# A change to a kernel

A Trainium2 kernel in raw Bass. Each change is traced through the code before it is run; then its result is given, and at the end why.

## The inputs

From the reference program:

~~~python
kernel_name = 'mk_perceiver_d1_seqx_r4_8b0b00'
~~~

The reference program's inputs, by name, type and shape:

~~~text
x: float32 [128, 32, 256]
ctx_1024: float32 [128, 257, 256]
mask_BxSxS2_ff0: float32 [128, 32, 257]
L0_xattn_Wq: float32 [256, 256]
L0_xattn_bq: float32 [256]
L0_xattn_Wk: float32 [256, 256]
L0_xattn_bk: float32 [256]
L0_xattn_Wv: float32 [256, 256]
L0_xattn_bv: float32 [256]
L0_xattn_Wo: float32 [256, 256]
L0_xattn_bo: float32 [256]
L0_attn_W_in: float32 [784, 256]
L0_attn_conv_w: float32 [768, 4]
L0_attn_conv_b: float32 [768]
L0_attn_A_param: float32 [16]
L0_attn_dt_bias: float32 [16]
L0_attn_W_out: float32 [256, 256]
L0_ffn_w_router: float32 [8, 256]
L0_ffn_w_gate: float32 [8, 256, 704]
L0_ffn_w_up: float32 [8, 256, 704]
L0_ffn_w_down: float32 [8, 704, 256]
~~~

## The kernel

This version passes the check below. Parts that the changes do not touch are left out, as marked.

~~~python
import concourse.bass as bass
from concourse import mybir
from contextlib import ExitStack
F32 = mybir.dt.float32
F32R = mybir.dt.float32r
I32 = mybir.dt.int32
U32 = mybir.dt.uint32
ALU = mybir.AluOpType
ACT = mybir.ActivationFunctionType
AX = mybir.AxisListType
P = 128
B, Q, S, D = 128, 32, 257, 256
H, HD = 16, 16
E, F, TOPK = 8, 704, 2
NH = D // P
# ... lines 16 to 18 left out
TOK = B * Q
HG = P // Q
NG = H // HG
# ... lines 22 to 25 left out
NC = 3 * D // P
EPS = 1e-5
FC = (F + P - 1) // P
# ... lines 29 to 36 stand in the diff
TCOL = (E + 1) * TPE
ATANH = [2 * k + 1 for k in range(7, 0, -1)]
PARAMS = dict(wq=NH * D, wk=NH * D, wv=NH * D, wo=NH * D, wdt=NH * H, wout=NH * D,
              wrt=NH * E, bq=NH, bk=NH, bv=NH, bo=D, convw=NC * KC, convb=NC, apar=H, dtb=H)
CONSTS = dict(ident=P, sel=Q, hm=HG, dm=HG, er=D, ep=D, trib=P, tris=P, ones=P, gt=Q, le=Q,
              bm8=P // HD, iota8=E, tok=2 * TOPK, nhalf=1, eps=1)
def columns(widths):
    at, out = 0, {}
# ... lines 45 to 49 left out
CCOL, NCON = columns(CONSTS)
def held(eng, met, *waits):
    for _, value in waits:
        if not isinstance(value, int):
            eng.compute_val(value)
    eng.wait_ge(*met)
    for sem, value in waits:
        at_least(eng, sem, value)
def at_least(eng, sem, value):
    if not isinstance(value, int) or value > 0:
        eng.wait_ge(sem, value)
def perceiver(nc, xd, ctxd, ctxl, maskd, pard, wxbcd, cond, padd, wgd, wud, wdd, outd):
    zbuf = nc.dram_tensor("zbuf", (TOK, D), F32).ap()
    table = nc.dram_tensor("slot_table", (P * TCOL, 4), I32).ap()
    d_high = nc.dram_tensor("d_high", (P, E * FC * D), F32).ap()
    d_low = nc.dram_tensor("d_low", (P, E * FC * D), F32).ap()
    keep = ExitStack()
    with keep:
        con = keep.enter_context(nc.sbuf_tensor("con", [P, NCON], F32))
        wg = keep.enter_context(nc.sbuf_tensor("wg", [P, E, NH, F], F32))
        wu = keep.enter_context(nc.sbuf_tensor("wu", [P, E, NH, F], F32))
        wd = keep.enter_context(nc.sbuf_tensor("wd", [P, E, FC, D], F32R))
# ... lines 72 to 78 stand in the diff
        wd_in = keep.enter_context(nc.semaphore("wd_in"))
        def cst(name):
            a, b = CCOL[name]
            return con[:, a:b]
        attend(nc, xd, ctxd, ctxl, maskd, pard, wxbcd, cond, padd, wgd, wud, wdd, d_high, d_low, zbuf, table, outd, con, cst, wg, wu, wd,
               par, tab, info, tab_in, info_done, w_in, wd_in)
        spare = [par[:, TCOL * 4:], con[:, CCOL["er"][0]:CCOL["tris"][1]]]
# ... lines 86 to 88 left out
def attend(nc, xd, ctxd, ctxl, maskd, pard, wxbcd, cond, padd, wgd, wud, wdd, d_high, d_low, zbuf, table, outd, con, cst, wg, wu, wd,
           par, tab, info, tab_in, info_done, w_in, wd_in):
    own = ExitStack()
    with own:
        def sb(name, shape, dt=F32):
            return own.enter_context(nc.sbuf_tensor(name, shape, dt))
        def ps(name):
            return own.enter_context(nc.psum_tensor(name, [P, 512], F32))
        def sem(name):
# ... lines 98 to 106 stand in the diff
        def halves(name):
            return prm(name).rearrange("p (a n) -> p a n", a=NH)
        wq, wk, wv, wo = (halves(n) for n in ("wq", "wk", "wv", "wo"))
        wdt, wout, wrt = (halves(n) for n in ("wdt", "wout", "wrt"))
        ident, ones = cst("ident"), cst("ones")
        room = wd[:, :, :, :].rearrange("p e c d -> p (e c d)").bitcast(F32)
        used = [0]
        def part(n):
            used[0] += n
            assert used[0] <= E * FC * D
            return room[:, used[0] - n:used[0]]
# ... lines 118 to 139 left out
        raw, raw_hi, raw_lo = part(PIECE), part(PIECE), part(PIECE)
        xt, z1 = part(D), part(D)
# ... lines 142 to 158 left out
        spare = wg[:, :, :, :].rearrange("p e c n -> p (e c n)")
        cut = [0]
# ... lines 161 to 175 left out
        SC = [ps(f"sc{r}") for r in range(NG)]
        PT = ps("pt")
        M = ps("m")
# ... lines 179 to 209 left out
        ynT_ready, ynT_done, y_ready, x2_done = sem("ynT_ready"), sem("ynT_done"), sem("y_ready"), sem("x2_done")
# ... lines 211 to 215 left out
        ranked, rank_done, gate_sum, whole, col_done, row_a, row_b = (
            sem("ranked"), sem("rank_done"), sem("gate_sum"), sem("whole"), sem("col_done"), sem("row_a"), sem("row_b"))
        pay_done, chosen_done = sem("pay_done"), sem("chosen_done")
# ... lines 219 to 225 stand in the diff
            for i in range(4):
                tile(i)
            with eng.Fori(4, NT - 3) as i:
# ... lines 229 to 242 left out
        def _(sp):
            def load_ctx(i, b):
                if not (isinstance(i, int) and i == 0):
                    sp.wait_ge(lo_done, 4 * i + b - 3)
                sp.dma_start(ctx[:, b:b + 1], ctxd[:, bass.ds(4 * i + b, 1), :, :]).then_inc(ctx_in[b], 16)
# ... lines 248 to 254 left out
            def load_x(i):
                if not (isinstance(i, int) and i == 0):
                    sp.wait_ge(z1_done, i)
                sp.dma_start(xt[:, :], xd[bass.ds(P * i, P), :]).then_inc(xt_in, 16)
            def load_residual(j):
                if not (isinstance(j, int) and j == 0):
                    sp.wait_ge(x1_done, j)
                sp.dma_start(xr[:, :], xd[bass.ds(P * j, P), :]).then_inc(xr_in, 16)
            def store_z3(j):
                sp.wait_ge(z3_done, j + 1)
                sp.dma_start(outd[bass.ds(P * j, P), :], x2[:, :]).then_inc(x2_out, 16)
                sp.dma_start(zbuf[bass.ds(P * j, P), :], z3[:, :]).then_inc(z3_out, 16)
# ... lines 267 to 335 left out
        def _(pe):
            def mm(out, lhsT, rhs, start=True, stop=True):
                return nc.tensor.matmul(out, lhsT, rhs, start=start, stop=stop)
# ... lines 339 to 348 left out
            def project_k(i, b):
                n = 4 * i + b
                pe.wait_ge(lo_done, n + 1)
                hi, lo = ctx_hi[:, b % 2], ctx_lo[:, b % 2]
# ... lines 353 to 361 left out
            def project_v(i, b):
                n = 4 * i + b
                hi, lo = ctx_hi[:, b % 2], ctx_lo[:, b % 2]
# ... lines 365 to 593 left out
            turn_z1(1)
            steps(pe, tile)
# ... lines 596 to 603 stand in the diff
            def copy(out, in_, **kw):
                return nc.scalar.activation(out, in_, ACT.Copy, **kw)
# ... lines 606 to 639 left out
            def take2(dst, ready, done, j):
                act.wait_ge(ready, j + 1)
                copy(dst[:, :, :], M2).then_inc(done, 1)
            def take_z1T(i):
                take2(z1T, z1T_ready, z1T_done, i)
            def keep(j):
# ... lines 646 to 648 left out
            def decays(j):
                act.wait_ge(cum_ready, j + 1)
                at_least(act, rn_done, j)
                nc.scalar.activation(dtv[:, 6, :], M[:, 0:H], ACT.Exp).then_inc(ep_done, 1)
                nc.scalar.activation(dtv[:, 7, :], M[:, 0:H], ACT.Exp, scale=-1.0).then_inc(en_done, 1)
# ... lines 654 to 732 left out
        def _(dve):
# ... lines 734 to 814 left out
            def link(ins, j, k):
                ins.then_inc(soft, 1)
                dve.wait_ge(soft, NSOFT * j + k)
# ... lines 818 to 878 left out
            def select_index(j):
                held(dve, (init, 2), (top_done, j + 1))
                V.max_index(mi[:, :], lg[:, 1, :], lg[:, 0, :]).then_inc(index_done, 1)
                V.tensor_tensor(sv[:, 0, 0:1], lg[:, 1, 1:2], lg[:, 1, 0:1], ALU.subtract).then_inc(diff_done, 1)
            def select_number(j):
                dve.wait_ge(index_done, j + 1)
                V.tensor_copy(sv[:, 2, :], mi[:, 0:TOPK]).then_inc(expert_done, 1)
            def select_one_hot(j):
                dve.wait_ge(expert_done, j + 1)
                V.tensor_tensor(oh[:, :, :], cst("iota8").unsqueeze(1).broadcast_to([P, TOPK, E]),
                                sv[:, 2, :].unsqueeze(2).broadcast_to([P, TOPK, E]), ALU.is_equal).then_inc(oh_done, 1)
            def select_both(j):
                dve.wait_ge(oh_done, j + 1)
                at_least(dve, chosen_done, j + 1)
                V.tensor_tensor(lg[:, 2, :], oh[:, 0, :], oh[:, 1, :], ALU.add).then_inc(mm_done, 1)
            def take_ranks(j):
# ... lines 895 to 897 left out
                V.tensor_tensor(chosen[:, :], chosen[:, :], lg[:, 2, :], ALU.add).then_inc(chosen_done, 1)
            def place(j):
                gate = pay[:, :, 2:3].bitcast(F32).rearrange("p k c -> p (k c)")
                dve.wait_ge(ranked, j + 1)
                V.tensor_reduce(sv[:, 3, :], ohr[:, :, :], AX.X, ALU.add).then_inc(rank_done, 1)
                dve.wait_ge(gate_e, j + 1)
                V.tensor_scalar(sv[:, 4, 0:1], sv[:, 1, 0:1], 1.0, None, ALU.add).then_inc(gate_sum, 1)
                dve.wait_ge(rank_done, j + 1)
                V.tensor_copy(ri[:, 0, :], sv[:, 3, :]).then_inc(whole, 1)
                V.tensor_scalar(sv[:, 5, :], sv[:, 3, :], float(TCOL), None, ALU.mult).then_inc(row_a, 1)
# ... lines 908 to 917 left out
                V.tensor_copy(pay[:, :, 0:2], tokf[:, :].rearrange("p (k c) -> p k c", k=TOPK)).then_inc(pay_done, 1)
                dve.wait_ge(pay_done, 5 * j + 2)
                V.tensor_tensor(gate[:, 1:2], gate[:, 0:1], sv[:, 1, 0:1], ALU.mult).then_inc(pay_done, 1)
                V.tensor_scalar(tokf[:, :], tokf[:, :], float(P), None, ALU.add).then_inc(pay_done, 1)
                dve.wait_ge(col_done, j + 1)
                dve.wait_ge(row_b, j + 1)
                V.scalar_tensor_tensor(ri[:, 2, :], ri[:, 1, :], 1.0 - P * TCOL, sv[:, 6, :], ALU.mult, ALU.add
# ... lines 925 to 950 stand in the diff
                    k[0] += 1
                    ins.then_inc(ssd_dve, 1)
                    dve.wait_ge(ssd_dve, k[0])
                dve.wait_ge(ssd_pe, 1)
                link(V.memset(xp[:, :, 0:KC - 1], 0.0))
                link(V.tensor_copy(xp[:, :, KC - 1:], M[:, 0:NC * Q].rearrange("p (c l) -> p c l", c=NC)))
# ... lines 957 to 1082 left out
        def _(pool):
            G = nc.gpsimd
# ... lines 1085 to 1130 left out
            def piece_low(k):
                pool.wait_ge(raw_high, k + 1)
                at_least(pool, raw_out, 32 * k)
                G.tensor_tensor(raw_lo.bitcast(F32R), raw, raw_hi, ALU.subtract).then_inc(raw_low, 1)
# ... lines 1135 to 1172 left out
def experts(nc, zbuf, outd, cst, spare, wg, wu, wd, d_low, tab, info, tab_in, info_done, w_in, wd_in):
    own = ExitStack()
    with own:
        def sb(name, shape, dt=F32):
            return own.enter_context(nc.sbuf_tensor(name, shape, dt))
# ... lines 1178 to 1218 stand in the diff
            body(2, 0)
            with eng.Fori(3, NSLOT - 2, 2) as t:
                body(t, 1)
                body(t + 1, 0)
            body(NSLOT - 2, 1)
# ... lines 1224 to 1237 stand in the diff
            with sp.Fori(3, NSLOT, 2) as t:
                load_low(t, 1)
                load_low(t + 1, 0)
        @block.tensor
# ... lines 1242 to 1266 stand in the diff
                    for c in range(NH):
                        last = product(bank[:, f, 0:FH], [z[:, s, c, :] for z in zT],
# ... lines 1269 to 1294 stand in the diff
                    turn_z(t + 1, 1 - s)
# ... lines 1296 to 1337 stand in the diff
                if not last:
                    split_gate(t + 1, 1 - s)
                silu(t)
                if not last:
                    take_z(t + 1, 1 - s)
                    split_up(t + 1)
                if not first:
# ... lines 1345 to 1353 stand in the diff
        @block.vector
        def _(dve):
# ... lines 1356 to 1382 stand in the diff
                if not last:
                    split_gate(t + 1, 1 - s)
                    take_z(t + 1, 1 - s)
                gate_up(t)
# ... lines 1387 to 1425 stand in the diff
            with pool.Fori(3, NSLOT - 2, 2) as t:
                body(t, 1)
# ... lines 1428 to 1436 stand in the diff
    from concourse.bass_utils import run_bass_kernel_spmd as run
    a = {k: np.asarray(v) for k, v in inputs.items()}
    def rows(w):
        return np.ascontiguousarray(w.reshape(-1, P, w.shape[1]).transpose(1, 0, 2)).reshape(P, -1)
# ... lines 1441 to 1460 left out
    con = np.concatenate([const[n].astype(f32) for n in CONSTS], axis=1)
# ... lines 1462 to 1470 left out
    arrays = dict(x=a["x"].reshape(TOK, D), ctx=ctxT, ctx_last=ctxT[:, :, :, LAST].transpose(0, 2, 1),
                  mask=a["mask_BxSxS2_ff0"], par=par, wxbc=rows(w_in[:, :3 * D]).reshape(P, NH, 3 * D),
                  con=con, pad=pad.reshape(P, -1),
                  wg=cols(a["L0_ffn_w_gate"]), wu=cols(a["L0_ffn_w_up"]), wd=cols(down))
# ... lines 1475 to 1481 left out
~~~

## The check

Each version is built for the chip and then run in the instruction-level simulator with its race detector on. The run must end, and the outputs must be finite and agree with the reference within bounds. A version can fail by a data race, a semaphore race, a deadlock, NaN or inf, wrong values, a read of memory that it has not written, or a refusal by the build. The simulator fills memory that was never written with NaN and refuses most reads of bytes that still belong to an earlier tile. The race detector takes semaphore waits and drains, with what follows from them, as order. Queue order serves between TensorE's matmuls and transposes, except in the row-tile case below; on another engine it does not order a compute instruction's write after an earlier compute instruction's read, whatever the distance. It also counts as data races, when nothing orders them, two engines on one PSUM bank and 32-partition quadrant, reads included; two matmuls from different row tiles of one tiling mode into one bank and quadrant; and two Pool instructions in which different Q7 cores both read or both write the same 16 partitions, the cores being counted from each operand's start partition. A wait on an engine's compute instruction covers its earlier compute instructions. Most reads of SBUF or PSUM bytes last written under another tensor's name are refused, padding included.

## Change 1, to the kernel above

~~~diff
--- before.py
+++ after.py
@@ -29,8 +29,10 @@
 FL = F - (FC - 1) * P
 DV = 4
 FH = F // 2
-NSLOT = (TOK * TOPK + E * (P - 1)) // P
-assert NSLOT % 2 == 1
+NPAIR = (TOK * TOPK // P - E) // 2
+NSLOT = (TOK * TOPK + E * (P - 1)) // P - 2 * NPAIR
+NTILE = NPAIR + NSLOT
+assert NSLOT % 2 == 1 and NPAIR % 2 == 0 and NTILE <= P and 2 * FL == P
 PIECE = 2 * D
 PIECES = E * FC * D // PIECE
 TPE = TOK // P
@@ -72,7 +74,7 @@
         par = keep.enter_context(nc.sbuf_tensor("par", [P, NPAR], F32))
         tab = par[:, 0:TCOL * 4].bitcast(I32).rearrange("p (n c) -> p n c", c=4)
         assert TCOL * 4 <= 3 * NH * D
-        info = keep.enter_context(nc.sbuf_tensor("info", [P, 2, NSLOT + 1], I32))
+        info = keep.enter_context(nc.sbuf_tensor("info", [P, 2, NTILE + 1], I32))
         tab_in = keep.enter_context(nc.semaphore("tab_in"))
         info_done = keep.enter_context(nc.semaphore("info_done"))
         w_in = keep.enter_context(nc.semaphore("w_in"))
@@ -98,9 +100,15 @@
             return own.enter_context(nc.semaphore(name))
         chosen = sb("chosen", [P, E])
         cnt = sb("cnt", [P, 2, E])
-        cnti = sb("cnti", [P, E], I32)
-        past = sb("past", [P, 2, E])
-        tl = sb("tl", [P, 5])
+        cnti = sb("cnti", [P, 2, E], I32)
+        cum = sb("cum", [P, 2, E])
+        most = sb("most", [P, E + 1])
+        taken = sb("taken", [P, E + 1])
+        rest = sb("rest", [P, E])
+        jump = sb("jump", [P, 3, E])
+        past = sb("past", [P, 4, E])
+        base = sb("base", [P, 1])
+        tl = sb("tl", [P, 8])
         def prm(name):
             a, b = PCOL[name]
             return par[:, a:b]
@@ -219,7 +227,7 @@
         ssd_pe, ssd_act, ssd_dve = sem("ssd_pe"), sem("ssd_act"), sem("ssd_dve")
         init, soft_sum, soft_max = sem("init"), sem("soft_sum"), sem("soft_max")
         NSOFT = len(ATANH) + 6
-        PLAN = 10
+        PLAN = 25
         cnt_ready, plan, plan_ready = sem("cnt_ready"), sem("plan"), sem("plan_ready")
         block = own.enter_context(nc.Block(no_gpsimd_drain=True))
         def steps(eng, tile):
@@ -596,8 +604,8 @@
             pe.wait_ge(chosen_done, NT + 1)
             mm(M[:, 0:E], ones, chosen[:, :]).then_inc(cnt_ready, 1)
             pe.wait_ge(plan, PLAN)
-            for k in range(2):
-                last = mm(M[0:1, (k + 1) * P:(k + 2) * P], tl[:, 3 + k:4 + k], ident)
+            for k in range(4):
+                last = mm(SC[0][0:1, k * P:(k + 1) * P], tl[:, 4 + k:5 + k], ident)
             last.then_inc(plan_ready, 1)
         @block.scalar
         def _(act):
@@ -925,26 +933,44 @@
                                        ).then_inc(pay_done, 1)
             def plan_tiles():
                 k = [0]
-                def link(ins):
+                def step(ins, then=0):
                     k[0] += 1
                     ins.then_inc(plan, 1)
-                    if k[0] < PLAN:
-                        dve.wait_ge(plan, k[0])
+                    if then:
+                        dve.wait_ge(plan, then)
                 number = cst("tok")[:, 0:1]
+                tiles_e, pairs_e = cnt[:, 0, :], cnt[:, 1, :]
+                step(V.memset(most[:, 0:1], 0.0))
+                step(V.memset(taken[:, E:E + 1], 0.0))
                 dve.wait_ge(cnt_ready, 1)
-                link(V.tensor_scalar(cnti[:, :], M[:, 0:E], float(P - 1), None, ALU.add))
-                link(V.tensor_scalar(cnti[:, :], cnti[:, :], P.bit_length() - 1, None, ALU.logical_shift_right))
-                link(V.tensor_copy(cnt[:, 0, :], cnti[:, :]))
-                link(V.tensor_tensor_scan(cnt[:, 1, :], ones[:, 0:E], cnt[:, 0, :], 0.0, ALU.mult, ALU.add))
-                link(V.tensor_scalar(past[:, 0, :], cnt[:, 1, :], number, None, ALU.is_le))
-                link(V.tensor_tensor(past[:, 1, :], past[:, 0, :], cnt[:, 0, :], ALU.mult))
-                link(V.tensor_reduce(tl[:, 0:2], past[:, :, :], AX.X, ALU.add))
-                link(V.tensor_tensor(tl[:, 2:3], number, tl[:, 1:2], ALU.subtract))
-                link(V.scalar_tensor_tensor(tl[:, 3:4], tl[:, 0:1], float(TPE), tl[:, 2:3], ALU.mult, ALU.add))
-                link(V.tensor_scalar(tl[:, 4:5], tl[:, 0:1], float(E - 1), None, ALU.min))
+                step(V.tensor_scalar(cnti[:, 0, :], M[:, 0:E], float(P - 1), None, ALU.add), 3)
+                step(V.tensor_scalar(cnti[:, 0, :], cnti[:, 0, :], P.bit_length() - 1, None, ALU.logical_shift_right), 4)
+                step(V.tensor_scalar(cnti[:, 1, :], cnti[:, 0, :], 1, None, ALU.logical_shift_right))
+                step(V.tensor_copy(tiles_e, cnti[:, 0, :]), 5)
+                step(V.tensor_copy(pairs_e, cnti[:, 1, :]), 7)
+                step(V.tensor_tensor_scan(cum[:, 0, :], ones[:, 0:E], pairs_e, 0.0, ALU.mult, ALU.add))
+                step(V.tensor_scalar(jump[:, 0, :], pairs_e, -2.0, float(TPE), ALU.mult, ALU.add), 8)
+                step(V.tensor_scalar(most[:, 1:E + 1], cum[:, 0, :], float(NPAIR), None, ALU.min))
+                step(V.tensor_scalar(past[:, 0, :], cum[:, 0, :], number, None, ALU.is_le), 10)
+                step(V.tensor_tensor(taken[:, 0:E], most[:, 1:E + 1], most[:, 0:E], ALU.subtract), 11)
+                step(V.tensor_tensor(past[:, 1, :], past[:, 0, :], jump[:, 0, :], ALU.mult), 12)
+                step(V.scalar_tensor_tensor(rest[:, :], taken[:, 0:E], -2.0, tiles_e, ALU.mult, ALU.add))
+                step(V.tensor_tensor(jump[:, 1, :], taken[:, 1:E + 1], taken[:, 0:E], ALU.subtract), 14)
+                step(V.tensor_tensor_scan(cum[:, 1, :], ones[:, 0:E], rest[:, :], 0.0, ALU.mult, ALU.add), 15)
+                step(V.scalar_tensor_tensor(jump[:, 2, :], jump[:, 1, :], 2.0, rest[:, :], ALU.mult, ALU.subtract))
+                step(V.scalar_tensor_tensor(base[:, :], taken[:, 0:1], 2.0, number, ALU.mult, ALU.add), 16)
+                step(V.tensor_scalar(past[:, 2, :], cum[:, 1, :], number, None, ALU.is_le), 19)
+                step(V.scalar_tensor_tensor(past[:, 3, :], jump[:, 2, :], float(TPE), past[:, 2, :], ALU.add, ALU.mult), 20)
+                step(V.tensor_reduce(tl[:, 0:4], past[:, :, :], AX.X, ALU.add), 21)
+                step(V.scalar_tensor_tensor(tl[:, 4:5], number, 2.0, tl[:, 1:2], ALU.mult, ALU.add))
+                step(V.tensor_scalar(tl[:, 5:6], tl[:, 0:1], float(E - 1), None, ALU.min))
+                step(V.tensor_tensor(tl[:, 6:7], tl[:, 3:4], base[:, :], ALU.add))
+                step(V.tensor_scalar(tl[:, 7:8], tl[:, 2:3], float(E - 1), None, ALU.min))
+                assert k[0] == PLAN
                 dve.wait_ge(plan_ready, 1)
-                V.tensor_copy(info[0:1, :, :], M[0:1, P:3 * P].rearrange("p (k n) -> p k n", k=2)[:, :, 0:NSLOT + 1]
-                              ).then_inc(info_done, 1)
+                rows = SC[0][0:1, :].rearrange("p (k n) -> p k n", k=4)
+                V.tensor_copy(info[0:1, :, 0:NPAIR], rows[:, 0:2, 0:NPAIR]).then_inc(info_done, 1)
+                V.tensor_copy(info[0:1, :, NPAIR:NTILE], rows[:, 2:4, 0:NSLOT]).then_inc(info_done, 1)
             def ssd():
                 k = [0]
                 def link(ins):
@@ -1178,41 +1204,84 @@
         def sem(name):
             return own.enter_context(nc.semaphore(name))
         ident = cst("ident")
-        gi = sb("gi", [P, 2, 4], I32)
-        oi = sb("oi", [P, 2, 4], I32)
-        zg, sg, yb = (spare[0][:, at:at + 2 * n].rearrange("p (s n) -> p s n", s=2)
-                      for at, n in ((0, D), (2 * D, FH), (2 * D + F, D)))
+        F2 = 2 * P
+        FULL = FC - 1
+        GU = 2 * FULL * P + 2 * FL
+        SPLIT_A, SPLIT_B = 2, 4
+        ZW, HK, WW = 2 * NH * F2, 2 * (FC + 2) * F2, 2 * NH * GU
+        places = dict(w=WW, z0=ZW, z1=ZW, x=768, ht=HK, dl=FC * D)
+        begin, at = {}, 0
+        for name, n in places.items():
+            begin[name] = at
+            at += n
+        room = sb("room", [P, at], F32R)
+        def part(name, skip, n):
+            return room[:, begin[name] + skip:begin[name] + skip + n]
+        def cut(name, skip, *shapes):
+            out = []
+            for shape in shapes:
+                n = 1
+                for k in shape:
+                    n *= k
+                names = " ".join("abcd"[:len(shape)])
+                sizes = {"abcd"[k]: shape[k] for k in range(len(shape))}
+                out.append(part(name, skip, n).rearrange(f"p ({names}) -> p {names}", **sizes))
+                skip += n
+            return out
+        gi, oi = sb("gi", [P, 2, 2, 4], I32), sb("oi", [P, 2, 2, 4], I32)
+        gi1, oi1 = sb("gi1", [P, 2, 4], I32), sb("oi1", [P, 2, 4], I32)
+        w2 = cut("w", 0, (NH, GU), (NH, GU))
+        zT2 = [cut(f"z{s}", 0, (NH, F2), (NH, F2)) for s in range(2)]
+        hT2 = cut("ht", 0, (FC + 2, F2), (FC + 2, F2))
+        dl2, = cut("dl", 0, (FC, D))
+        zg2 = spare[0][:, 0:4 * D].rearrange("p (s h n) -> p s h n", s=2, h=2)
+        sg2 = spare[1][:, 0:F2]
+        hf = [spare[1][:, F2:2 * F2], spare[1][:, 2 * F2:3 * F2]]
+        yb2 = spare[0][:, 2 * D + F + 52:2 * D + F + 52 + 2 * D].rearrange("p (h n) -> p h n", h=2)
+        zg, sg, yb = (spare[0][:, o:o + 2 * n].rearrange("p (s n) -> p s n", s=2)
+                      for o, n in ((0, D), (2 * D, FH), (2 * D + F, D)))
         hb = spare[1][:, 0:FC * P]
-        assert spare[1].shape[1] >= FC * P
-        zT = [sb(f"zT_{h}", [P, 2, NH, P], F32R) for h in ("hi", "lo")]
-        hT = [sb(f"hT_{h}", [P, FC, P], F32R) for h in ("hi", "lo")]
-        dl = sb("dl", [P, 2, FC, D], F32R)
-        gw = [sb(f"gw_{h}", [P, 2, NH, F], F32R) for h in ("hi", "lo")]
-        uw = [sb(f"uw_{h}", [P, NH, F], F32R) for h in ("hi", "lo")]
-        GB = own.enter_context(nc.psum_tensor("gate_p", [P, 2, 512], F32))
-        UB = own.enter_context(nc.psum_tensor("up_p", [P, 2, 512], F32))
-        HB = [own.enter_context(nc.psum_tensor(f"ht_p{k}", [P, 512], F32)) for k in range(2)]
-        YB = own.enter_context(nc.psum_tensor("y_p", [P, 512], F32))
-        ZB = own.enter_context(nc.psum_tensor("z_p", [P, 512], F32))
+        assert spare[1].shape[1] >= FC * P and spare[0].shape[1] >= 4 * D + F + 52
+        g0, u1 = cut("w", 0, (2, NH, F), (2, NH, F))
+        g1, hT = cut("x", 2 * F2, (2, NH, F), (2, FC, P))
+        gw = [[g0[:, h], g1[:, h]] for h in range(2)]
+        uw = [u1[:, h] for h in range(2)]
+        zT = cut("z0", 0, (2, NH, P), (2, NH, P))
+        dl = cut("z1", 0, (FC, D)) + cut("dl", 0, (FC, D))
+        ALL = own.enter_context(nc.psum_tensor("all_p", [P, 8, 512], F32))
+        G2, Y2, Z2 = [ALL[:, k, :] for k in range(3)], [ALL[:, 3 + k, 0:D] for k in range(2)], ALL[:, 5, :]
+        GB, UB = ALL[:, 0:2, :], ALL[:, 6:8, :]
+        HB, YB, ZB = [ALL[:, 2, :], ALL[:, 3, :]], ALL[:, 4, :], ALL[:, 5, :]
         gi_done, oi_done = sem("gi_done"), sem("oi_done")
         zg_in = [sem(f"zg_in{s}") for s in range(2)]
+        z_ready, z_high, z_done = sem("z_ready"), sem("z_high"), sem("z_done")
+        a_high, a_low, b_high, b_low = sem("a_high"), sem("a_low"), sem("b_high"), sem("b_low")
+        gu_ready, sg_done, hf_done, h_high, h_low = (sem("gu_ready"), sem("sg_done"), sem("hf_done"), sem("h_high"),
+                                                     sem("h_low"))
+        dl2_in, yp_ready, yp_done = sem("dl2_in"), sem("yp_ready"), sem("yp_done")
         y_out = sem("y_out")
-        zT_ready, zT_done = sem("zT_ready"), sem("zT_done")
-        g_ready, u_ready, silu_done, h_done = sem("g_ready"), sem("u_ready"), sem("silu_done"), sem("h_done")
-        hT_ready, zT_high, blank = sem("hT_ready"), sem("zT_high"), sem("blank")
-        hT_high, hT_done = sem("hT_high"), sem("hT_done")
-        dl_in = [sem(f"dl_in{s}") for s in range(2)]
-        gw_high, gw_done = sem("gw_high"), sem("gw_done")
-        uw_high, uw_done = sem("uw_high"), sem("uw_done")
-        y_ready, y_done = sem("y_ready"), sem("y_done")
+        u_ready, hT_ready, blank = sem("u_ready"), sem("hT_ready"), sem("blank")
+        dl_in = [sem("dl_in"), dl2_in]
+        CHUNKS, OUTS, Z_ROWS = FC * NPAIR, 2 * NPAIR, 16 * NPAIR
+        LOWS = [0, 16 * NPAIR]
         block = own.enter_context(nc.Block(no_gpsimd_drain=True))
+        def pair_expert(p):
+            return info[0:1, 1, bass.ds(p, 1)]
         def expert_of(t):
-            return info[0:1, 1, bass.ds(t, 1)]
+            return info[0:1, 1, bass.ds(t + NPAIR, 1)]
         def of(w, e, *at):
             one = w[:, bass.ds(e, 1)]
             return one[(slice(None), slice(None), *at)].rearrange("p o c n -> p (o c n)")
         def flat(part):
             return part.rearrange("p c n -> p (c n)")
+        def pairs(eng, body):
+            body(0, 0)
+            body(1, 1)
+            with eng.Fori(2, NPAIR - 2, 2) as p:
+                body(p, 0)
+                body(p + 1, 1)
+            body(NPAIR - 2, 0)
+            body(NPAIR - 1, 1)
         def tiles(eng, body):
             body(0, 0, first=True)
             body(1, 1)
@@ -1224,14 +1293,42 @@
             body(NSLOT - 1, 0, last=True)
         def turn(t, s):
             return t // 2 if isinstance(t, int) else (t - s) // 2
+        def final(p):
+            return isinstance(p, int) and p == NPAIR - 1
+        def full_chunks(w, e, side, first, last):
+            raw = w[:, bass.ds(e, 1), :, first * P:last * P].rearrange("p o c (k n) -> p (o c) k n", n=P)
+            halves = [h[:, :, 2 * first * P:2 * last * P].rearrange("p c (k s n) -> p c k s n", s=2, n=P)[:, :, :, side, :]
+                      for h in w2]
+            return raw, halves
+        def short_chunk(w, e, side):
+            o = 2 * FULL * P + side * FL
+            return (w[:, bass.ds(e, 1), :, FULL * P:F].rearrange("p o c n -> p (o c) n"), [h[:, :, o:o + FL] for h in w2])
+        def slot(s, k):
+            return 2 * s + k if k < 2 else k + 2
+        def rows_of(k):
+            return slice(0, FL if k == FULL else P)
         @block.sync
         def _(sp):
+            def load_pair(p):
+                e = nc.sync.value_load(pair_expert(p), min_val=0, max_val=E - 1)
+                at_least(sp, yp_ready, 2 * p)
+                sp.dma_start(flat(dl2).bitcast(F32).unsqueeze(1),
+                             d_low.rearrange("p (e n) -> p e n", e=E)[:, bass.ds(e, 1)]).then_inc(dl2_in, 16)
             def load_low(t, s):
                 e = nc.sync.value_load(expert_of(t), min_val=0, max_val=E - 1)
-                at_least(sp, y_ready, t - 1)
-                sp.dma_start(dl[:, s].rearrange("p c n -> p (c n)").bitcast(F32).unsqueeze(1),
+                if isinstance(t, int) and t == 0:
+                    sp.wait_ge(gu_ready, CHUNKS)
+                if isinstance(t, int) and t == 1:
+                    sp.wait_ge(yp_ready, OUTS)
+                if not (isinstance(t, int) and t < 2):
+                    sp.wait_ge(yp_ready, t + OUTS - 1)
+                sp.dma_start(flat(dl[s]).bitcast(F32).unsqueeze(1),
                              d_low.rearrange("p (e n) -> p e n", e=E)[:, bass.ds(e, 1)]).then_inc(dl_in[s], 16)
             sp.wait_ge(info_done, 1)
+            load_pair(0)
+            with sp.Fori(1, NPAIR) as p:
+                load_pair(p)
+            sp.wait_ge(info_done, 2)
             load_low(0, 0)
             load_low(1, 1)
             load_low(2, 0)
@@ -1242,25 +1339,76 @@
         def _(pe):
             def mm(out, lhsT, rhs, start=True, stop=True):
                 return nc.tensor.matmul(out, lhsT, rhs, start=start, stop=stop)
+            def turn_pair(p, s):
+                pe.wait_ge(zg_in[s], 32 * (turn(p, s) + 1))
+                at_least(pe, z_done, p)
+                for a in range(NH):
+                    for h in range(2):
+                        o = a * F2 + h * P
+                        last = nc.tensor.transpose(Z2[:, o:o + P], zg2[:, s, h, a * P:(a + 1) * P], ident)
+                last.then_inc(z_ready, 1)
             def turn_z(t, s):
-                pe.wait_ge(zg_in[s], 16 * (t // 2 + 1) if isinstance(t, int) else 16 * ((t - s) // 2 + 1))
-                at_least(pe, zT_done, t)
+                pe.wait_ge(zg_in[s], 16 * (turn(t, s) + 1) + Z_ROWS)
+                pe.wait_ge(z_done, t + NPAIR)
                 for a in range(NH):
                     last = nc.tensor.transpose(ZB[:, a * P:(a + 1) * P], zg[:, s, a * P:(a + 1) * P], ident)
-                last.then_inc(zT_ready, 1)
+                last.then_inc(z_ready, 1)
+            def chunk(p, s, k):
+                if k == 0:
+                    pe.wait_ge(z_done, p + 1)
+                    pe.wait_ge(a_low, SPLIT_A * (p + 1))
+                if k == 2:
+                    pe.wait_ge(b_low, SPLIT_B * p + 2)
+                if k == FULL:
+                    pe.wait_ge(b_low, SPLIT_B * (p + 1))
+                at_least(pe, hf_done, FC * p + k - 2)
+                (zh, zl), (wh, wl) = zT2[s], w2
+                for side in range(1 if k == FULL else 2):
+                    o = 2 * k * P + side * P
+                    for c in range(NH):
+                        for j, (w, z) in enumerate(((wh, zh), (wh, zl), (wl, zh))):
+                            last = mm(G2[k % 3][:, side * F2:(side + 1) * F2], w[:, c, o:o + P], z[:, c, :],
+                                      c == 0 and j == 0, c == NH - 1 and j == 2)
+                last.then_inc(gu_ready, 1)
+            def down_pair(p, s):
+                e = nc.tensor.value_load(pair_expert(p), min_val=0, max_val=E - 1)
+                pe.wait_ge(h_low, FC * (p + 1))
+                pe.wait_ge(dl2_in, 16 * (p + 1))
+                for h in range(2):
+                    at_least(pe, yp_done, 2 * p + h - 1)
+                    for c in range(FC):
+                        r, at = rows_of(c), slot(s, c)
+                        hh, hl = (x[r, at, h * P:(h + 1) * P] for x in hT2)
+                        wh, wl = wd[r, bass.ds(e, 1), c, :].rearrange("p o n -> p (o n)"), dl2[r, c, :]
+                        for j, (a, b) in enumerate(((hh, wh), (hh, wl), (hl, wh))):
+                            last = mm(Y2[h], a, b, c == 0 and j == 0, c == FC - 1 and j == 2)
+                    last.then_inc(yp_ready, 1)
+            def body2(p, s):
+                chunk(p, s, 0)
+                chunk(p, s, 1)
+                if not (isinstance(p, int) and p == 0):
+                    down_pair(p - 1, 1 - s)
+                if final(p):
+                    turn_z(0, 0)
+                else:
+                    turn_pair(p + 1, 1 - s)
+                for k in range(2, FC):
+                    chunk(p, s, k)
             def product(out, x, w, first, last):
                 (xh, xl), (wh, wl) = x, w
                 for k, (a, b) in enumerate(((xh, wh), (xh, wl), (xl, wh))):
                     ins = mm(out, a, b, first and k == 0, last and k == 2)
                 return ins
             def gate(t, s):
-                pe.wait_ge(zT_done, t + 1)
-                pe.wait_ge(gw_done, t + 1)
-                at_least(pe, silu_done, t)
-                inner(GB, s, [w[:, s] for w in gw]).then_inc(g_ready, 1)
+                if isinstance(t, int) and t == 0:
+                    pe.wait_ge(hf_done, CHUNKS)
+                pe.wait_ge(z_done, t + NPAIR + 1)
+                pe.wait_ge(a_low, t + SPLIT_A * NPAIR + 1)
+                pe.wait_ge(sg_done, t + CHUNKS)
+                inner(GB, s, [w[s] for w in gw]).then_inc(gu_ready, 1)
             def up(t, s):
-                pe.wait_ge(uw_done, t + 1)
-                at_least(pe, h_done, t)
+                pe.wait_ge(b_low, t + SPLIT_B * NPAIR + 1)
+                pe.wait_ge(hf_done, t + CHUNKS)
                 inner(UB, s, uw).then_inc(u_ready, 1)
             def inner(bank, s, w):
                 for f in range(2):
@@ -1269,26 +1417,26 @@
                                        [p[:, c, f * FH:(f + 1) * FH] for p in w], c == 0, c == NH - 1)
                 return last
             def turn_h(t):
-                pe.wait_ge(h_done, t + 1)
+                if isinstance(t, int) and t == 0:
+                    pe.wait_ge(yp_done, OUTS)
+                pe.wait_ge(hf_done, t + CHUNKS + 1)
                 for k in range(2):
-                    at_least(pe, hT_done, 2 * t)
+                    pe.wait_ge(h_low, 2 * t + CHUNKS)
                     for c in range(4 * k, min(4 * k + 4, FC)):
                         last = nc.tensor.transpose(HB[k][:, (c % 4) * P:(c % 4 + 1) * P], hb[:, c * P:(c + 1) * P], ident)
                     last.then_inc(hT_ready, 1)
             def down(t, s):
                 e = nc.tensor.value_load(expert_of(t), min_val=0, max_val=E - 1)
-                pe.wait_ge(hT_done, 2 * t + 2)
-                pe.wait_ge(dl_in[s], 16 * (turn(t, s) + 1))
-                at_least(pe, y_done, t)
+                pe.wait_ge(h_low, 2 * t + CHUNKS + 2)
+                pe.wait_ge(dl_in[s], 16 * (turn(t, s) + 1) + LOWS[s])
+                pe.wait_ge(yp_done, t + OUTS)
                 for c in range(FC):
-                    last = product(YB[:, 0:D], [h[:, c, :] for h in hT],
-                                   (wd[:, bass.ds(e, 1), c, :].rearrange("p o n -> p (o n)"), dl[:, s, c, :]),
+                    last = product(YB[:, 0:D], [hT[:, h, c, :] for h in range(2)],
+                                   (wd[:, bass.ds(e, 1), c, :].rearrange("p o n -> p (o n)"), dl[s][:, c, :]),
                                    c == 0, c == FC - 1)
-                last.then_inc(y_ready, 1)
+                last.then_inc(yp_ready, 1)
             def body(t, s, first=False, last=False):
-                if first:
-                    turn_z(t, s)
-                else:
+                if not first:
                     turn_h(t - 1)
                 gate(t, s)
                 if not last:
@@ -1296,42 +1444,120 @@
                 up(t, s)
                 if not first:
                     down(t - 1, 1 - s)
+            turn_pair(0, 0)
             pe.wait_ge(wd_in, 16 * E)
+            pairs(pe, body2)
+            down_pair(NPAIR - 1, 1)
+            pe.wait_ge(info_done, 2)
             pe.wait_ge(blank, 1)
             tiles(pe, body)
             turn_h(NSLOT - 1)
             down(NSLOT - 1, 0)
         @block.scalar
         def _(act):
-            def silu(t):
-                act.wait_ge(g_ready, t + 1)
-                at_least(act, h_done, t)
-                nc.scalar.activation(sg[:, :, :], GB[:, :, 0:FH], ACT.Silu).then_inc(silu_done, 1)
             def high(dst, src, done):
                 nc.scalar.activation(dst, src, ACT.Copy).then_inc(done, 1)
+            def high_a(p):
+                e = nc.scalar.value_load(pair_expert(p), min_val=0, max_val=E - 1)
+                if not (isinstance(p, int) and p == 0):
+                    act.wait_ge(gu_ready, FC * p - FC + 2)
+                for side, w in enumerate((wg, wu)):
+                    raw, halves = full_chunks(w, e, side, 0, 2)
+                    high(halves[0], raw, a_high)
+            def high_b(p, side):
+                e = nc.scalar.value_load(pair_expert(p), min_val=0, max_val=E - 1)
+                at_least(act, gu_ready, FC * p)
+                raw, halves = full_chunks((wg, wu)[side], e, side, 2, FULL)
+                high(halves[0], raw, b_high)
+            def high_short(p):
+                e = nc.scalar.value_load(pair_expert(p), min_val=0, max_val=E - 1)
+                at_least(act, gu_ready, FC * p)
+                for side, w in enumerate((wg, wu)):
+                    raw, halves = short_chunk(w, e, side)
+                    high(halves[0], raw, b_high)
+            def high_z(p, s):
+                act.wait_ge(z_ready, p + 1)
+                if not (isinstance(p, int) and p < 2):
+                    act.wait_ge(gu_ready, FC * (p - 1))
+                high(flat(zT2[s][0]), Z2, z_high)
+            def silu2(p, k):
+                r = rows_of(k)
+                act.wait_ge(gu_ready, FC * p + k + 1)
+                at_least(act, hf_done, FC * p + k)
+                nc.scalar.activation(sg2[r, :], G2[k % 3][r, 0:F2], ACT.Silu).then_inc(sg_done, 1)
+            def high_h(p, s, k):
+                r = rows_of(k)
+                act.wait_ge(hf_done, FC * p + k + 1)
+                if k < 2:
+                    if not (isinstance(p, int) and p < 2):
+                        act.wait_ge(yp_ready, 2 * p - 2)
+                else:
+                    at_least(act, yp_ready, 2 * p)
+                high(hT2[0][r, slot(s, k), :], hf[k % 2][r, :], h_high)
+            def take_y2(p, s, h):
+                act.wait_ge(yp_ready, 2 * p + h + 1)
+                act.wait_ge(oi_done, p + 1)
+                if not (isinstance(p, int) and p == 0):
+                    act.wait_ge(y_out, 16 * (2 * p + h - 1))
+                nc.scalar.activation(yb2[:, h, :], Y2[h], ACT.Copy, scale=oi[:, s, h, 2:3].bitcast(F32)
+                                     ).then_inc(yp_done, 1)
+            def body2(p, s):
+                begun = not (isinstance(p, int) and p == 0)
+                if begun:
+                    silu2(p - 1, FULL)
+                    high_h(p - 1, 1 - s, FULL)
+                high_b(p, 0)
+                silu2(p, 0)
+                high_b(p, 1)
+                high_h(p, s, 0)
+                silu2(p, 1)
+                high_short(p)
+                high_h(p, s, 1)
+                if not final(p):
+                    high_a(p + 1)
+                if begun:
+                    take_y2(p - 1, 1 - s, 0)
+                    take_y2(p - 1, 1 - s, 1)
+                if final(p):
+                    take_z(0, 0)
+                else:
+                    high_z(p + 1, 1 - s)
+                for k in range(2, FULL):
+                    silu2(p, k)
+                    high_h(p, s, k)
+            def silu(t):
+                act.wait_ge(gu_ready, t + CHUNKS + 1)
+                act.wait_ge(hf_done, t + CHUNKS)
+                nc.scalar.activation(sg[:, :, :], GB[:, :, 0:FH], ACT.Silu).then_inc(sg_done, 1)
             def take_z(t, s):
-                act.wait_ge(zT_ready, t + 1)
+                act.wait_ge(z_ready, t + NPAIR + 1)
+                if isinstance(t, int) and t == 0:
+                    act.wait_ge(gu_ready, CHUNKS - FC)
                 at_least(act, u_ready, t - 1)
-                high(flat(zT[0][:, s]), ZB[:, 0:NH * P], zT_high)
+                high(flat(zT[0][:, s]), ZB[:, 0:NH * P], z_high)
             def split_gate(t, s):
                 e = nc.scalar.value_load(expert_of(t), min_val=0, max_val=E - 1)
-                at_least(act, g_ready, t - 1)
-                high(flat(gw[0][:, s]), of(wg, e), gw_high)
+                if isinstance(t, int) and t == 1:
+                    act.wait_ge(yp_ready, OUTS)
+                act.wait_ge(gu_ready, CHUNKS if isinstance(t, int) and t < 2 else t + CHUNKS - 1)
+                high(flat(gw[0][s]), of(wg, e), a_high)
             def split_up(t):
                 e = nc.scalar.value_load(expert_of(t), min_val=0, max_val=E - 1)
                 at_least(act, u_ready, t)
-                high(flat(uw[0][:, :, :]), of(wu, e), uw_high)
+                high(flat(uw[0]), of(wu, e), b_high)
             def take_h(t):
-                at_least(act, y_ready, t)
+                act.wait_ge(yp_ready, t + OUTS)
                 act.wait_ge(hT_ready, 2 * t + 1)
-                high(flat(hT[0][:, 0:4, :]), HB[0][:, :], hT_high)
+                high(flat(hT[:, 0, 0:4, :]), HB[0][:, :], h_high)
                 act.wait_ge(hT_ready, 2 * t + 2)
-                high(flat(hT[0][:, 4:FC, :]), HB[1][:, 0:2 * P], hT_high)
+                high(flat(hT[:, 0, 4:FC, :]), HB[1][:, 0:2 * P], h_high)
             def take_y(t, s):
-                act.wait_ge(y_ready, t + 1)
-                act.wait_ge(oi_done, t + 1)
-                nc.scalar.activation(yb[:, s, :], YB[:, 0:D], ACT.Copy, scale=oi[:, s, 2:3].bitcast(F32)
-                                     ).then_inc(y_done, 1)
+                act.wait_ge(yp_ready, t + OUTS + 1)
+                act.wait_ge(oi_done, t + NPAIR + 1)
+                if isinstance(t, int) and t == 0:
+                    act.wait_ge(y_out, 16 * OUTS)
+                nc.scalar.activation(yb[:, s, :], YB[:, 0:D], ACT.Copy, scale=oi1[:, s, 2:3].bitcast(F32)
+                                     ).then_inc(yp_done, 1)
             def body(t, s, first=False, last=False):
                 if not first:
                     take_h(t - 1)
@@ -1345,9 +1571,16 @@
                     take_y(t - 1, 1 - s)
             act.wait_ge(info_done, 1)
             act.wait_ge(w_in, 16 * 2 * E)
+            high_a(0)
+            high_z(0, 0)
+            pairs(act, body2)
+            silu2(NPAIR - 1, FULL)
+            high_h(NPAIR - 1, 1, FULL)
+            act.wait_ge(info_done, 2)
             split_gate(0, 0)
-            take_z(0, 0)
             split_up(0)
+            take_y2(NPAIR - 1, 1, 0)
+            take_y2(NPAIR - 1, 1, 1)
             tiles(act, body)
             take_h(NSLOT - 1)
             take_y(NSLOT - 1, 0)
@@ -1356,27 +1589,77 @@
             V = nc.vector
             def low(dst, src, hi, done):
                 V.tensor_tensor(dst, src, hi.bitcast(F32), ALU.subtract).then_inc(done, 1)
+            def low_a(p):
+                e = V.value_load(pair_expert(p), min_val=0, max_val=E - 1)
+                for side, w in enumerate((wg, wu)):
+                    raw, halves = full_chunks(w, e, side, 0, 2)
+                    dve.wait_ge(a_high, SPLIT_A * p + side + 1)
+                    low(halves[1], raw, halves[0], a_low)
+            def low_b(p, side):
+                e = V.value_load(pair_expert(p), min_val=0, max_val=E - 1)
+                raw, halves = full_chunks((wg, wu)[side], e, side, 2, FULL)
+                dve.wait_ge(b_high, SPLIT_B * p + side + 1)
+                low(halves[1], raw, halves[0], b_low)
+            def low_short(p):
+                e = V.value_load(pair_expert(p), min_val=0, max_val=E - 1)
+                for side, w in enumerate((wg, wu)):
+                    raw, halves = short_chunk(w, e, side)
+                    dve.wait_ge(b_high, SPLIT_B * p + side + 3)
+                    low(halves[1], raw, halves[0], b_low)
+            def low_z(p, s):
+                dve.wait_ge(z_high, p + 1)
+                low(flat(zT2[s][1]), Z2, flat(zT2[s][0]), z_done)
+            def gate_up2(p, k):
+                r = rows_of(k)
+                dve.wait_ge(sg_done, FC * p + k + 1)
+                up_at = G2[k % 3][FL:P, 0:F2] if k == FULL else G2[k % 3][:, F2:2 * F2]
+                V.tensor_tensor(hf[k % 2][r, :], sg2[r, :], up_at, ALU.mult).then_inc(hf_done, 1)
+            def low_h(p, s, k):
+                r = rows_of(k)
+                dve.wait_ge(h_high, FC * p + k + 1)
+                low(hT2[1][r, slot(s, k), :], hf[k % 2][r, :], hT2[0][r, slot(s, k), :], h_low)
+            def body2(p, s):
+                begun = not (isinstance(p, int) and p == 0)
+                if begun:
+                    gate_up2(p - 1, FULL)
+                    low_h(p - 1, 1 - s, FULL)
+                low_b(p, 0)
+                gate_up2(p, 0)
+                low_b(p, 1)
+                low_h(p, s, 0)
+                gate_up2(p, 1)
+                low_short(p)
+                low_h(p, s, 1)
+                if not final(p):
+                    low_a(p + 1)
+                if final(p):
+                    take_z(0, 0)
+                else:
+                    low_z(p + 1, 1 - s)
+                for k in range(2, FULL):
+                    gate_up2(p, k)
+                    low_h(p, s, k)
             def split_gate(t, s):
                 e = V.value_load(expert_of(t), min_val=0, max_val=E - 1)
-                dve.wait_ge(gw_high, t + 1)
-                low(flat(gw[1][:, s]), of(wg, e), flat(gw[0][:, s]), gw_done)
+                dve.wait_ge(a_high, t + SPLIT_A * NPAIR + 1)
+                low(flat(gw[1][s]), of(wg, e), flat(gw[0][s]), a_low)
             def split_up(t):
                 e = V.value_load(expert_of(t), min_val=0, max_val=E - 1)
-                dve.wait_ge(uw_high, t + 1)
-                low(flat(uw[1][:, :, :]), of(wu, e), flat(uw[0][:, :, :]), uw_done)
+                dve.wait_ge(b_high, t + SPLIT_B * NPAIR + 1)
+                low(flat(uw[1]), of(wu, e), flat(uw[0]), b_low)
             def take_z(t, s):
-                dve.wait_ge(zT_high, t + 1)
-                low(flat(zT[1][:, s]), ZB[:, 0:NH * P], flat(zT[0][:, s]), zT_done)
+                dve.wait_ge(z_high, t + NPAIR + 1)
+                low(flat(zT[1][:, s]), ZB[:, 0:NH * P], flat(zT[0][:, s]), z_done)
             def gate_up(t):
-                dve.wait_ge(silu_done, t + 1)
+                dve.wait_ge(sg_done, t + CHUNKS + 1)
                 dve.wait_ge(u_ready, t + 1)
                 at_least(dve, hT_ready, 2 * t)
                 V.tensor_tensor(hb[:, 0:F].rearrange("p (f n) -> p f n", f=2), sg[:, :, :], UB[:, :, 0:FH], ALU.mult
-                                ).then_inc(h_done, 1)
+                                ).then_inc(hf_done, 1)
             def take_h(t):
-                dve.wait_ge(hT_high, 2 * t + 2)
-                low(flat(hT[1][:, 0:4, :]), HB[0][:, :], flat(hT[0][:, 0:4, :]), hT_done)
-                low(flat(hT[1][:, 4:FC, :]), HB[1][:, 0:2 * P], flat(hT[0][:, 4:FC, :]), hT_done)
+                dve.wait_ge(h_high, 2 * t + CHUNKS + 2)
+                low(flat(hT[:, 1, 0:4, :]), HB[0][:, :], flat(hT[:, 0, 0:4, :]), h_low)
+                low(flat(hT[:, 1, 4:FC, :]), HB[1][:, 0:2 * P], flat(hT[:, 0, 4:FC, :]), h_low)
             def body(t, s, first=False, last=False):
                 if not first:
                     take_h(t - 1)
@@ -1387,39 +1670,74 @@
                 if not last:
                     split_up(t + 1)
             dve.wait_ge(info_done, 1)
+            low_a(0)
+            low_z(0, 0)
+            pairs(dve, body2)
+            gate_up2(NPAIR - 1, FULL)
+            low_h(NPAIR - 1, 1, FULL)
             V.memset(hb[:, F:FC * P], 0.0).then_inc(blank, 1)
             split_gate(0, 0)
-            take_z(0, 0)
             split_up(0)
             tiles(dve, body)
             take_h(NSLOT - 1)
         @block.gpsimd
         def _(pool):
             G = nc.gpsimd
+            def pair_owners(dst, p, done):
+                col = G.value_load(info[0:1, 0, bass.ds(p, 1)], min_val=0, max_val=TCOL - 2)
+                G.tensor_copy(dst, tab[:, bass.ds(col, 2), :]).then_inc(done, 1)
+            def gather_pair(p, s):
+                if not (isinstance(p, int) and p < 2):
+                    pool.wait_ge(z_ready, p - 1)
+                pair_owners(gi[:, s], p, gi_done)
+                held(pool, (tab_in, 16), (gi_done, p + 1))
+                for h in range(2):
+                    G.indirect_dma_start(zg2[:, s, h, :], None, zbuf[:, :],
+                                         bass.IndirectOffsetOnAxis(gi[:, s, h, 0:1].bitcast(U32), 0)).then_inc(zg_in[s], 16)
+            def scatter_pair(p, s):
+                for h in range(2):
+                    held(pool, (tab_in, 16), (oi_done, p + 1), (yp_done, 2 * p + h + 1), (y_out, 16 * (2 * p + h)))
+                    G.indirect_dma_start(outd[:, :], bass.IndirectOffsetOnAxis(oi[:, s, h, 1:2].bitcast(U32), 0),
+                                         yb2[:, h, :], None, compute_op=ALU.add).then_inc(y_out, 16)
+            def body2(p, s):
+                if not (isinstance(p, int) and p >= NPAIR - 2):
+                    gather_pair(p + 2, s)
+                if isinstance(p, int) and p == NPAIR - 1:
+                    pool.wait_ge(info_done, 2)
+                    pool.wait_ge(z_ready, NPAIR - 1)
+                    gather(0, 0)
+                    gather(1, 1)
+                if not (isinstance(p, int) and p == 0):
+                    pair_owners(oi[:, 1 - s], p - 1, oi_done)
+                    scatter_pair(p - 1, 1 - s)
             def owners(dst, t, done):
-                col = G.value_load(info[0:1, 0, bass.ds(t, 1)], min_val=0, max_val=TCOL - 1)
+                col = G.value_load(info[0:1, 0, bass.ds(t + NPAIR, 1)], min_val=0, max_val=TCOL - 1)
                 G.tensor_copy(dst.unsqueeze(1), tab[:, bass.ds(col, 1), :]).then_inc(done, 1)
             def gather(t, s):
-                at_least(pool, zT_ready, t - 1)
-                owners(gi[:, s, :], t, gi_done)
-                held(pool, (tab_in, 16), (gi_done, t + 1))
+                if not (isinstance(t, int) and t < 2):
+                    pool.wait_ge(z_ready, t + NPAIR - 1)
+                owners(gi1[:, s, :], t, gi_done)
+                held(pool, (tab_in, 16), (gi_done, t + NPAIR + 1))
                 G.indirect_dma_start(zg[:, s, :], None, zbuf[:, :],
-                                     bass.IndirectOffsetOnAxis(gi[:, s, 0:1].bitcast(U32), 0)).then_inc(zg_in[s], 16)
+                                     bass.IndirectOffsetOnAxis(gi1[:, s, 0:1].bitcast(U32), 0)).then_inc(zg_in[s], 16)
             def scatter(t, s):
-                held(pool, (tab_in, 16), (oi_done, t + 1), (y_done, t + 1), (y_out, 16 * t))
-                G.indirect_dma_start(outd[:, :], bass.IndirectOffsetOnAxis(oi[:, s, 1:2].bitcast(U32), 0),
+                held(pool, (tab_in, 16), (oi_done, t + NPAIR + 1), (yp_done, t + OUTS + 1), (y_out, 16 * t + 16 * OUTS))
+                G.indirect_dma_start(outd[:, :], bass.IndirectOffsetOnAxis(oi1[:, s, 1:2].bitcast(U32), 0),
                                      yb[:, s, :], None, compute_op=ALU.add).then_inc(y_out, 16)
             def body(t, s, first=False, last=False):
                 if not first:
-                    owners(oi[:, 1 - s, :], t - 1, oi_done)
+                    owners(oi1[:, 1 - s, :], t - 1, oi_done)
                 if not last:
                     gather(t + 2, s)
                 if not first:
                     scatter(t - 1, 1 - s)
             pool.wait_ge(info_done, 1)
             pool.wait_ge(tab_in, 16)
-            gather(0, 0)
-            gather(1, 1)
+            gather_pair(0, 0)
+            gather_pair(1, 1)
+            pairs(pool, body2)
+            pair_owners(oi[:, 1], NPAIR - 1, oi_done)
+            scatter_pair(NPAIR - 1, 1)
             body(0, 0, first=True)
             body(1, 1)
             body(2, 0)
@@ -1428,9 +1746,9 @@
                 body(t + 1, 0)
             body(NSLOT - 2, 1, last=True)
             body(NSLOT - 1, 0, last=True)
-            owners(oi[:, 0, :], NSLOT - 1, oi_done)
+            owners(oi1[:, 0, :], NSLOT - 1, oi_done)
             scatter(NSLOT - 1, 0)
-            pool.wait_ge(y_out, 16 * NSLOT)
+            pool.wait_ge(y_out, 16 * (NSLOT + OUTS))
 def kernel(**inputs):
     import numpy as np
     import concourse.bacc as bacc
~~~

### Trace

1. The diff in order.
- Constants: NPAIR, NSLOT, NTILE. `info` becomes [P,2,NTILE+1].
- attend: plan tiles grow (`cnti`, `cum`, `most`, `taken`, `rest`, `jump`, `past`, `base`, `tl`), and PLAN goes from 10 to 25.
- PE: four plan matmuls go to SC[0] instead of two to M.
- DVE: the plan is rewritten with selective waits, and two `info` copies give info_done 2.
- experts: one tensor `room` is cut into w, z0, z1, x, ht, dl. par and con spares are shared by zg2/zg/sg/yb/yb2 and sg2/hf/hb. One PSUM tensor `ALL` covers 8 banks.
- SP: load_pair, and new waits in load_low.
- PE, ACT, DVE and Pool: a pair phase of 28 trips, then the single phase with shifted semaphore bases. The `blank` memset now follows the pair phase.

2. Constants. TOK=4096, so 64 tiles and NPAIR=(64-8)//2=28. NSLOT=9208//128-56=15, NTILE=43, FL=64. The assert holds. The new `room` has 5632+1024+1024+768+4096+1536=14080 words. The removed zT, hT, dl, gw and uw had 1024+1536+3072+5632+2816=14080. gi and oi, with the new gi1 and oi1, grow by 32 words while info shrinks by 56. There is no space problem in experts. attend grows by a few hundred bytes, and its total is not printed.

3. Do the cuts fit? g0 and u1 fill w (5632). dl[0] takes z1 plus x[0:512]. g1 (2816) and hT (1536) start at x+512 and end at x+4864, the end of ht. In spare[0], yb2 ends at 1268+512=1780, the bound asserted. In spare[1], sg2 is 0:256, hf[0] is 256:512, hf[1] is 512:768 and hb is 0:768. All aliases keep one tensor name.

4. Plan arithmetic. The sum of tiles//2 is at least 28, so all pairs are real. Pair column: 2p plus the sum of (32-2*pairs_e) over past experts, which is correct. Slot column: the `jump[2]` terms telescope to 32e + 2*taken_e - cumulative rest + t, also correct. After the last expert `taken[:, E]` is 0, giving 256 and up, the empty region. The rest sum is at most 71-56=15.

5. Plan waits. `pairs_e` (7) reads cnti[1] (5) after wait 5. The first scan follows wait 7. `taken` (12) follows wait 10, `rest` (14) wait 12, the second scan (16) wait 14. `past[2]` (19) follows wait 16, `past[3]` wait 19, the reduce wait 20. Each read is covered. The PE waits for 25. SC[0]'s last attend readers are in omitted lines, so no finding rests on them.

6. PE and PSUM, pair phase. Chunk n=6p+k writes bank k%3 after `hf_done >= n-2`, which is gate_up2 of n-3. For p=0, k=3 this is 1; for p=2, k=0 it is 10. ACT reads first and DVE after sg_done, so no collision occurs. Z2 goes PE, z_ready, ACT, z_high, DVE, z_done, PE. Y2[h] waits for yp_done 2p+h-1, the previous use. In the short chunk the gate lies in rows 0:64 and the up part in rows 64:128. The DVE's operands are one SBUF and one PSUM, so the two-SBUF-input quadrant rule does not apply.

7. Weight splits. high_a waits for gu_ready 6p-4, so chunks 0 and 1 of the previous pair are read. high_b waits for 6p. DVE follows through a_high/b_high, and the PE waits for a_low 2(p+1), b_low 4p+2 and 4(p+1). The counts match.

8. hT2 and hf. Slots 0 to 3 alternate by s with yp_ready 2p-2; slots 4 to 7 wait for 2p. Is gate_up2(n)'s write of hf[n%2] ordered after low_h(n-2)'s read, both on DVE? silu2(n) waits for `hf_done >= n`, met by gate_up2(n-1), which stands after low_h(n-2) in the DVE queue. sg_done n+1 brings that back to DVE. This semaphore loop closes it; queue order would not have.

9. Deadlock. In body 27 the PE wants zg_in[0] at 16+448. Pool issues gather(0,0) after z_ready 27, which comes in body 25. down_pair(p-1) needs h_low 6p, supplied at the start of the ACT and DVE bodies. take_y2 needs oi_done p, issued by Pool before its scatter wait. All advance.

10. Transition of zg_in[1]. Pool waits only `z_ready, NPAIR - 1`, i.e. pairs 0 to 26, then gather(1,1) increments zg_in[1]. The PE's wait for 448 in turn_pair(27,1) stands in body 26, after down_pair(25). Scatter 25's yp_done covers only down_pair(25), not that wait. The zg bytes themselves (0:512) belong to pair 26 and are free. Yet no printed wait of Pool's on `zg_in[1]` or `z_ready` puts pair 27's gather before this increment. The Trainium skill (DMA: Bandwidth & Descriptors) warns that two DMAs in flight on one semaphore can fill each other's count. This is a possible semaphore race; both are indirect DMAs from one Pool queue.

11. Transition of DVE. The lines are `gate_up2(NPAIR - 1, FULL)`, `low_h(NPAIR - 1, 1, FULL)`, `V.memset(hb[:, F:FC * P], 0.0)`. low_h with k=5 waits for h_high 168 and reads hf[1][0:64], which is spare[1] columns 512:768. The memset writes columns 704:768 on partitions 0:128. They overlap in columns 704:768, partitions 0:64. Is there a wait between them? None is printed: memset directly follows low_h, and low_h's h_low increment is not waited on by DVE. The h_high wait precedes low_h, so it covers ACT's read and gate_up2's write, not low_h's own read. By the check, queue order on VectorE does not order a write after an earlier read. This is an unordered read and write on every schedule.

12. Other transitions. split_gate(0) overwrites w2's high half after gu_ready 168, which follows b_low and so the DVE reads. g1 over hT2 waits for yp_ready 56, which follows h_low 168. load_low(0,0) waits for gu_ready 168 and load_low(1,1) for yp_ready 56. take_y(0) waits for y_out 16*56. sg over zg2[1] follows the transposes of pair 27. These close.

13. Weighing. Values and progress appear right, so a numerical failure is unlikely. Two places: the shared `zg_in[1]` count, a doubt earlier in time and dependent on how increments of one Pool queue are treated, and the memset over `hf[1]`, which breaks the stated order rule outright. The second is ranked first. The forecast is a data race between low_h(27) and the blank memset, with the semaphore race as the alternative.

Verdict before the run: it fails with a data race (chance of passing: 14 in 100).

### Result

The version failed with a data race.

~~~text
RaceCondition: Single-core race (core 0)
WRITE(con) without proper synchronization with prior op READ(con) which is DVE instruction #4088, but this WRITE is only synchronized with DVE instructions through #4087.
Prior Instruction I-12160 : DVE TensorTensor wait:S[h_high]>=168 out=[dt.float32r@room_set+12288:[[14080, 64], [1, 256]]] in=[dt.float32@con_set+680:[[1150, 64], [1, 256]], dt.float32@room_set+10240:[[14080, 64], [1, 256]]] op=AluOpType.subtract  update:S[h_low]++1
Current Instruction I-12161 : DVE Memset out=[dt.float32@con_set+872:[[1150, 128], [1, 64]]] mode=Const constant=0  update:S[blank]++1
~~~

## Trying a fix

Step 11 found it: I-12160 is `low_h` reading `hf[1]` (con 680), I-12161 the `blank` memset (con 872), synchronized through #4087 only. It needs `h_low` at `CHUNKS`, 168. Step 10's unordered increment is the same slip in `zg_in[1]`; `z_ready` 28 closes it.

~~~diff
--- before.py
+++ after.py
@@ -1676,4 +1676,5 @@
             gate_up2(NPAIR - 1, FULL)
             low_h(NPAIR - 1, 1, FULL)
+            dve.wait_ge(h_low, CHUNKS)
             V.memset(hb[:, F:FC * P], 0.0).then_inc(blank, 1)
             split_gate(0, 0)
@@ -1707,4 +1708,5 @@
                     pool.wait_ge(z_ready, NPAIR - 1)
                     gather(0, 0)
+                    pool.wait_ge(z_ready, NPAIR)
                     gather(1, 1)
                 if not (isinstance(p, int) and p == 0):
~~~

The 168th `h_low` increment comes from the reading `low_h` itself, so the memset follows it. `z_ready` 28 puts `gather(1, 1)` after `turn_pair(27, 1)` and its wait for 448. That turn stands in body 26 and needs nothing from scatter 26, so Pool should not deadlock. No count or space total changes. The remaining risk is a fault in the single phase, or in left-out lines, that the first stop hid. Chance of passing: 82 in 100.

The patched version passed the check.

The run confirms that the wait on `h_low` cures the memset's race and that the wait for `z_ready` 28 brings no deadlock; the patched version was not run on a chip. No run tried that second hunk alone. It gives up issuing `gather(1, 1)` ahead of `turn_pair(27, 1)`, and the memset no longer overlaps `low_h`. "The same slip" is inexact: step 10's is an increment unordered against a wait, not a write after a read.

## Why change 1 failed

The deciding rule is the check's: outside TensorE, queue order does not order a compute instruction's write after an earlier compute instruction's read. Before the change, the memset followed `dve.wait_ge(info_done, 1)`, with no pair phase and no `hf` in those columns.

Harm on a chip stays unclear. The Trainium skill (VectorE: DVE Perf Modes) reports stale same-engine reads after writes, calls the DRAIN no visibility fence, and lets an instruction that is not held start earlier.

The trace in hindsight. The forecast of the trace was right, and step 11 decided it; step 13 ranked it first.

Step 10's doubt has only a partial basis in the code. An increment that a wait did not count is safe if it is ordered after that wait or after the increments that the wait counted. In the failing version `gather(1, 1)` lacked the first of these orders towards the wait for 448. The patched version supplies the first.

The patched version's pass bears out the closings of steps 4 to 9 and 12 in the simulator. Step 5 left SC[0]'s last attend readers open because their lines are left out.

To carry over. When a new phase reuses a scratch buffer under another view ahead of an existing write, find the last reader of the overlapping bytes and check that the write is ordered after it: for a compute instruction, by a wait on that reader's own increment, on that of a later compute instruction of its engine or on something that follows from either, or by a drain. Between two compute instructions outside TensorE, standing right behind the reader in the same queue is not enough.
